# Rebalancing the masking of neighbour scores between the tensor, Pool and vector engines, with a new send schedule for the by-target tiles and a written-out tail

A Trainium2 kernel in raw Bass, reviewed for correctness before it was run.

## The reference

~~~python
import numpy as np
import jax
import jax.numpy as jnp
def _softmax(x, axis=-1):
    return jax.nn.softmax(x, axis=axis)
def _gelu(x):
    return jax.nn.gelu(x, approximate=True)
def _silu(x):
    return jax.nn.silu(x)
def _sigmoid(x):
    return jax.nn.sigmoid(x)
def _layernorm(x, axis=-1, eps=1e-05):
    m = jnp.mean(x, axis=axis, keepdims=True)
    v = jnp.var(x, axis=axis, keepdims=True)
    return (x - m) / jnp.sqrt(v + eps)
def _scatter_add(tgt, idx, src, axis=0):
    return tgt.at[idx].add(src)
def _segment_sum(src, seg, n):
    return jax.ops.segment_sum(src, seg, n)
kernel_name = 'mk_adj_preln_d1_adj_r2_3db841'
def setup_inputs(seed: int=0):
    np.random.seed(seed)
    _w = jnp.asarray
    def _rec_inputs():
        import jax
        import jax.numpy as jnp
        _gk = jax.random.key(seed)
        x = -0.001547 + 1.001 * jax.random.normal(jax.random.fold_in(_gk, 1), (512, 128), jnp.float32)
        _a = jax.random.bernoulli(jax.random.fold_in(_gk, 2), 0.00390625, (512, 512))
        _a = jnp.logical_or(_a, jnp.swapaxes(_a, -1, -2))
        _a = jnp.logical_or(_a, jnp.eye(512, dtype=bool))
        adj = _a.astype(jnp.int32)
        return (x, adj)
    x, adj = _rec_inputs()
    def _L0_gnn_setup():
        import jax, jax.numpy as jnp
        import numpy as np
        BT, BN, D, H = (512, 512, 128, 8)
        DH = D // H
        key = jax.random.key(seed)
        ks = jax.random.split(key, 16)
        s = 1.0 / np.sqrt(D)
        return {'h_target': jax.random.normal(ks[0], (BT, D), jnp.float32), 'h_neigh': jax.random.normal(ks[1], (BN, D), jnp.float32), 'adjacency': jax.random.randint(ks[2], (BT, BN), 0, 2, jnp.int32), 'edge_types': jax.random.randint(ks[3], (BT, BN), 0, 2, jnp.int32), 'Wq': jax.random.normal(ks[4], (D, D), jnp.float32) * s, 'bq': jnp.zeros((D,), jnp.float32), 'Wk': jax.random.normal(ks[5], (D, D), jnp.float32) * s, 'bk': jnp.zeros((D,), jnp.float32), 'Wv': jax.random.normal(ks[6], (D, D), jnp.float32) * s, 'bv': jnp.zeros((D,), jnp.float32), 'Wo': jax.random.normal(ks[7], (D, D), jnp.float32) * s, 'bo': jnp.zeros((D,), jnp.float32), 'E': jax.random.normal(ks[8], (2, D), jnp.float32)}
    _L0_gnn_all = _L0_gnn_setup()
    _L0_gnn_in = {k: v for k, v in _L0_gnn_all.items() if k in ('h_neigh', 'Wq', 'bq', 'Wk', 'bk', 'Wv', 'bv', 'Wo', 'bo', 'E')}
    del _L0_gnn_all
    return {'x': x, 'adj': adj, 'L0_gnn_h_neigh': _L0_gnn_in['h_neigh'], 'L0_gnn_Wq': _L0_gnn_in['Wq'], 'L0_gnn_bq': _L0_gnn_in['bq'], 'L0_gnn_Wk': _L0_gnn_in['Wk'], 'L0_gnn_bk': _L0_gnn_in['bk'], 'L0_gnn_Wv': _L0_gnn_in['Wv'], 'L0_gnn_bv': _L0_gnn_in['bv'], 'L0_gnn_Wo': _L0_gnn_in['Wo'], 'L0_gnn_bo': _L0_gnn_in['bo'], 'L0_gnn_E': _L0_gnn_in['E']}
def reference(x, adj, L0_gnn_h_neigh, L0_gnn_Wq, L0_gnn_bq, L0_gnn_Wk, L0_gnn_bk, L0_gnn_Wv, L0_gnn_bv, L0_gnn_Wo, L0_gnn_bo, L0_gnn_E):
    import jax
    import jax.numpy as jnp
    def _L0_gnn_ref(h_target, h_neigh, adjacency, edge_types, Wq, bq, Wk, bk, Wv, bv, Wo, bo, E):
        import jax, jax.numpy as jnp
        import numpy as np
        BT, BN, D, H = (512, 512, 128, 8)
        DH = D // H
        Bt, d = h_target.shape
        Bn = h_neigh.shape[0]
        msg = h_neigh[None, :, :] + E[edge_types]
        q = (h_target @ Wq.T + bq).reshape(Bt, H, DH)
        k = (msg @ Wk.T + bk).reshape(Bt, Bn, H, DH)
        v = (msg @ Wv.T + bv).reshape(Bt, Bn, H, DH)
        scores = jnp.einsum('bhd,bnhd->bhn', q, k) / np.sqrt(DH).astype(np.float32)
        mask = adjacency[:, None, :] == 0
        scores = jnp.where(mask, jnp.float32(-1000000000.0), scores)
        attn = jax.nn.softmax(scores, axis=-1)
        attn = jnp.where(mask, jnp.float32(0.0), attn)
        out = jnp.einsum('bhn,bnhd->bhd', attn, v).reshape(Bt, d)
        return out @ Wo.T + bo
    h = jnp.maximum(_layernorm(x, axis=-1), 0.0)
    x = x + _L0_gnn_ref(h, L0_gnn_h_neigh, adj, adj, L0_gnn_Wq, L0_gnn_bq, L0_gnn_Wk, L0_gnn_bk, L0_gnn_Wv, L0_gnn_bv, L0_gnn_Wo, L0_gnn_bo, L0_gnn_E)
    return x
_drawn_inputs = setup_inputs
def setup_inputs(seed=0):
    import zlib
    import numpy as np
    out = dict(_drawn_inputs(seed))
    spreads = {'L0_gnn_bq': (0.0, 0.368),
     'L0_gnn_bk': (0.0, 0.8),
     'L0_gnn_bv': (0.0, 0.1),
     'L0_gnn_bo': (0.0, 0.1)}
    factors = {}
    for name, (base, spread) in spreads.items():
        noise = np.random.default_rng([zlib.crc32(name.encode()), seed]).standard_normal(out[name].shape)
        drawn = base * np.exp(spread * noise) if base else spread * noise
        out[name] = jnp.asarray(drawn.astype(out[name].dtype))
    for name, factor in factors.items():
        out[name] = (out[name] * factor).astype(out[name].dtype)
    return out
~~~

## The kernel before

This version passed the check below.

~~~python
from contextlib import ExitStack
import concourse.bass as bass
from concourse import mybir
B, N, D, H = 512, 512, 128, 8
DH = D // H
P = 128
BT, NT = B // P, N // P
PARTS, SLOTS = 3, 6
SLOT_PARTS = {"q": (0, 0, 1, 1, 0, 2), "k": (0, 1, 0, 1, 2, 0)}
HOME = {"q": (0, 2, 5), "k": (0, 1, 4)}
SIDE = {"q": 0, "k": 1}
PAIR_ROWS = DH * SLOTS
MAX_ROWS = 2
STACK = PAIR_ROWS + MAX_ROWS
G = 2
HG = H // G
CT = P // HG
MASKED = -(2.0**30)
FLOOR = -(2.0**29)
TINY = 1e-30
EPS = 1e-5
A_BANKS = (0, 3, 4)
A_AHEAD = 8
B_BANKS = (1, 2, 6)
ACC_BANK, MAX_BANK, MISC_BANK = 5, 7, 4
K_BANK, Q_BANKS, HT_BANKS, V_BANK = 0, (1, 2), (3, 4), 5
PICK_BANK = {"k": 6, "q": 7}
WARM_BANK, FILL_BANK = 5, 2
POOL_TILE = 2
ORDER = [(h, t) for h in range(H - 2) for t in range(NT)] + [(h, t) for t in range(NT) for h in (H - 2, H - 1)]
AT = {tile: k for k, tile in enumerate(ORDER)}
ON_DVE = [(5, 0), (5, 2), (6, 0), (7, 0), (7, 1), (6, 2), (7, 2)]
LIVE_TILES = (1, 3)
ON_POOL = [(h, t) for h, t in ORDER if h < H - 2 and t in LIVE_TILES] + [(H - 2, 1)]
FIRST_PV_AT = (20, 21, 22, 23)
LAST_PV_AT = 29
def a_tiles_before(k):
    return min(H * BT, A_AHEAD + -(-(5 * (k + 1)) // 4))
def count_upto(tiles, tile):
    return tiles.index(tile) + 1
PIECES = ((0, 2), (2, BT - 2))
HALVES = 2
HB = B // HALVES
HT = BT // HALVES
TAIL_ACC, TAIL_SUMS, TAIL_SPREAD, TAIL_OUT = (0, 3), (4, 6), (1, 2), (5, 7)
WARM_UP = 10
KEEP_WARM = 1
def gnn_kernel(nc, x_in, adj_b, adj_n, pack_k, pack_w, bias_rows, out):
    f32, bf16, i32 = mybir.dt.float32, mybir.dt.bfloat16, mybir.dt.int32
    ACT = mybir.ActivationFunctionType
    ALU = mybir.AluOpType
    ctx = ExitStack()
    with ctx:
        def sb(name, shape, dt=f32):
            return ctx.enter_context(nc.sbuf_tensor(name, shape, dt))
        def sem(name):
            return ctx.enter_context(nc.semaphore(name))
        xt = sb("xt", [P, BT, D])
        xn = sb("xn", [P, BT, D])
        stats = sb("stats", [P, BT, 6])
        mean_var = sb("mean_var", [P, BT, 2])
        std = sb("std", [P, BT])
        rstd = sb("rstd", [P, BT])
        eps = sb("eps", [P, 1])
        warm = sb("warm", [P, 1])
        warm2 = sb("warm2", [P, 1])
        hT = sb("hT", [P, B])
        pk = sb("pk", [P, N + D + 4])
        hnT, wkT = pk[:, 0:N], pk[:, N:N + D]
        bq_col, bk_col, e1_col = (pk[:, N + D + i:N + D + i + 1] for i in range(3))
        pw = sb("pw", [P, 4 * D])
        wqT, wvT = pw[:, 0:D], pw[:, D:2 * D]
        brow = sb("brow", [P, 2 * D])
        bv_row, bo_row = brow[:, 0:D], brow[:, D:2 * D]
        msgT = sb("msgT", [P, N])
        split = sb("split", [P, SLOTS, 2, B], bf16)
        stack = sb("stack", [P, H, 2, B], bf16)
        adj_b_sb = sb("adj_b_sb", [P, BT * N], i32)
        adj_n_sb = sb("adj_n_sb", [P, NT * B], i32)
        mask_b = sb("mask_b", [P, BT, N], bf16)
        mask_n = sb("mask_n", [P, NT, B], bf16)
        V = sb("V", [P, NT, H, CT])
        masked_scores = sb("masked_scores", [P, len(A_BANKS), N], bf16)
        live = sb("live", [P, len(LIVE_TILES), B], i32)
        masked_n = sb("masked_n", [P, len(ON_DVE), B])
        row_max = sb("row_max", [P, H, BT])
        max_parts = sb("max_parts", [P, H, BT, MAX_ROWS], bf16)
        prob = sb("prob", [P, H, NT, B])
        ident = sb("ident", [P, P])
        ident16 = sb("ident16", [P, P], bf16)
        minus16 = sb("minus16", [P, P], bf16)
        ones = sb("ones", [P, 512], bf16)
        pick = {"q": sb("q_pick", [P, PARTS, PAIR_ROWS], bf16), "k": sb("k_pick", [P, PARTS, PAIR_ROWS], bf16)}
        pick_sum = sb("pick_sum", [P, HG])
        U = sb("U", [P, G, B])
        recip = sb("recip", [P, G, BT * HG])
        tiny = sb("tiny", [P, 1])
        ctxT = sb("ctxT", [P, G, B])
        resid = sb("resid", [P, BT, D])
        y = sb("y", [P, BT, D])
        ps = ctx.enter_context(nc.psum_tensor("ps", [P, 8, 512], f32))
        x_loaded, pk_loaded, pw_loaded, rows_loaded = (
            sem("x_loaded"), sem("pk_loaded"), sem("pw_loaded"), sem("rows_loaded"))
        adj_b_loaded, adj_n_loaded, ones_loaded = sem("adj_b_loaded"), sem("adj_n_loaded"), sem("ones_loaded")
        stacked = [sem(f"stacked{h}") for h in range(H)]
        stored = [sem(f"stored{i}") for i in range(HALVES)]
        eps_set, idents_zero, idents_ready, pick_ready, v_ones = (
            sem("eps_set"), sem("idents_zero"), sem("idents_ready"), sem("pick_ready"), sem("v_ones"))
        msg_ready, stats_ready, mean_ready, std_ready, rstd_ready, xn_ready = (
            sem("msg_ready"), sem("stats_ready"), sem("mean_ready"), sem("std_ready"), sem("rstd_ready"),
            sem("xn_ready"))
        xT_ready = [sem(f"xT_ready{i}") for i in range(HALVES)]
        hT_ready = [sem(f"hT_ready{i}") for i in range(HALVES)]
        k_projected, k_part_ready, k_part_taken, k_copied = (
            sem("k_projected"), sem("k_part_ready"), sem("k_part_taken"), sem("k_copied"))
        q_projected = [sem(f"q_projected{i}") for i in range(HALVES)]
        q_part_ready = [sem(f"q_part_ready{i}") for i in range(HALVES)]
        q_part_taken = [sem(f"q_part_taken{i}") for i in range(HALVES)]
        q_copied = sem("q_copied")
        picked = {"q": sem("q_picked"), "k": sem("k_picked")}
        pick_placed = {"q": sem("q_pick_placed"), "k": sem("k_pick_placed")}
        ones_set, picks_zero, picks_set = sem("ones_set"), sem("picks_zero"), sem("picks_set")
        v_projected, v_ready = sem("v_projected"), sem("v_ready")
        mask_b_ready, mask_n_ready, mask_b_pool_ready, last_mask_n_ready = (
            sem("mask_b_ready"), sem("mask_n_ready"), sem("mask_b_pool_ready"), sem("last_mask_n_ready"))
        live_ready, cut_done = sem("live_ready"), sem("cut_done")
        masked_ready = sem("masked_ready")
        scores_b, max_found, high_ready, max_split, max_turned, max_placed = (
            sem("scores_b"), sem("max_found"), sem("high_ready"), sem("max_split"), sem("max_turned"),
            sem("max_placed"))
        scores_n, exp_done, pv_done, u_ready = sem("scores_n"), sem("exp_done"), sem("pv_done"), sem("u_ready")
        sums_turned, tiny_ready, recip_ready, recip_spread, ctx_ready = (
            sem("sums_turned"), sem("tiny_ready"), sem("recip_ready"), sem("recip_spread"), sem("ctx_ready"))
        out_projected, resid_ready, y_ready = sem("out_projected"), sem("resid_ready"), sem("y_ready")
        block = ctx.enter_context(nc.Block())
        @block.sync
        def _(sp):
            sp.dma_start(xt[:, :, :], x_in).then_inc(x_loaded, 16)
            sp.dma_start(pw[:, :], pack_w).then_inc(pw_loaded, 16)
            sp.dma_start(brow[:, :], bias_rows.to_broadcast([P, 2 * D])).then_inc(rows_loaded, 16)
            sp.wait_ge(ones_set, 1)
            sp.dma_start(stack[PAIR_ROWS:STACK, :, SIDE["k"], :],
                         ones[0:MAX_ROWS, :].rearrange("p (h n) -> p h n", h=1).to_broadcast([MAX_ROWS, H, N])
                         ).then_inc(ones_loaded, 16)
            sp.wait_ge(k_part_ready, PARTS)
            sp.wait_ge(k_copied, 2)
            for i in range(HALVES):
                sp.wait_ge(q_part_ready[i], PARTS)
            sp.wait_ge(q_copied, 2)
            for h in range(1, H):
                sp.dma_start(stack[0:PAIR_ROWS, h, :, :], split[h:P:H, :, :, :]).then_inc(stacked[h], 16)
            sp.wait_ge(y_ready, 1)
            sp.dma_start(out[:, 0:PIECES[0][1] * D], y[:, 0:PIECES[0][1], :]).then_inc(stored[0], 16)
            sp.wait_ge(stored[0], 16)
        @block.gpsimd
        def _(pool):
            nc.gpsimd.memset(eps[:, :], EPS).then_inc(eps_set, 1)
            nc.gpsimd.memset(ident16[:, :], 0.0)
            nc.gpsimd.memset(ident[:, :], 0.0)
            nc.gpsimd.memset(minus16[:, :], 0.0)
            nc.gpsimd.memset(pick_sum[:, :], 0.0).then_inc(idents_zero, 1)
            pool.wait_ge(idents_zero, 1)
            for m, value in ((ident16, 1.0), (ident, 1.0), (minus16, -1.0)):
                nc.gpsimd.affine_select(out=m[:, :], in_=m[:, :], compare_op=ALU.not_equal, fill=value, base=0,
                                        pattern=[[-1, P]], channel_multiplier=1).then_inc(idents_ready, 1)
            nc.gpsimd.affine_select(out=pick_sum[:, :], in_=pick_sum[:, :], compare_op=ALU.not_equal, fill=1.0,
                                    base=-DH, pattern=[[-CT, HG]], channel_multiplier=1).then_inc(pick_ready, 1)
            nc.gpsimd.memset(V[:, :, :, :], 1.0).then_inc(v_ones, 1)
            nc.gpsimd.memset(tiny[:, :], TINY).then_inc(tiny_ready, 1)
            pool.wait_ge(tiny_ready, 1)
            for j in range(HG):
                nc.gpsimd.memset(tiny[j * CT:j * CT + DH, :], 0.0).then_inc(tiny_ready, 1)
            pool.wait_ge(tiny_ready, 1 + HG)
            pool.wait_ge(adj_b_loaded, 16)
            for t in range(POOL_TILE, BT):
                nc.gpsimd.tensor_scalar(mask_b[:, t, :], adj_b_sb[:, t * N:(t + 1) * N], 0.0, MASKED,
                                        ALU.is_equal, ALU.mult).then_inc(mask_b_pool_ready, 1)
            def split_max(h):
                pool.wait_ge(max_found, (h + 1) * BT)
                nc.gpsimd.tensor_copy(max_parts[:, h, :, 0], row_max[:, h, :]).then_inc(high_ready, 1)
                pool.wait_ge(high_ready, h + 1)
                nc.gpsimd.tensor_tensor(max_parts[:, h, :, 1], row_max[:, h, :], max_parts[:, h, :, 0],
                                        ALU.subtract).then_inc(max_split, 1)
            def cut(h, t):
                pool.wait_ge(exp_done, AT[h, t] + 1)
                bits = prob[:, h, t, :].bitcast(i32)
                nc.gpsimd.tensor_tensor(bits, bits, live[:, LIVE_TILES.index(t), :], ALU.mult).then_inc(cut_done, 1)
            pool.wait_ge(x_loaded, 16)
            pool.wait_ge(rows_loaded, 16)
            nc.gpsimd.tensor_tensor(resid[:, :, :], xt[:, :, :],
                                    bo_row.rearrange("p (t c) -> p t c", t=1).to_broadcast([P, BT, D]),
                                    ALU.add).then_inc(resid_ready, 1)
            split_max(0)
            split_max(1)
            pool.wait_ge(live_ready, 1)
            for h in range(H - 2):
                cut(h, 1)
                split_max(h + 2)
                cut(h, 3)
            cut(H - 2, 1)
        @block.scalar
        def _(act):
            act.dma_start(pk[:, :], pack_k).then_inc(pk_loaded, 16)
            act.dma_start(adj_b_sb[:, :], adj_b).then_inc(adj_b_loaded, 16)
            act.dma_start(adj_n_sb[:, :], adj_n).then_inc(adj_n_loaded, 16)
            act.wait_ge(eps_set, 1)
            nc.scalar.activation(warm[:, :], eps[:, :], ACT.Sqrt)
            act.wait_ge(pk_loaded, 16)
            nc.scalar.activation(msgT[:, :], hnT, ACT.Identity, bias=e1_col).then_inc(msg_ready, 1)
            act.wait_ge(mean_ready, 1)
            nc.scalar.activation(std[:, :], mean_var[:, :, 1], ACT.Sqrt, bias=eps[:, :]).then_inc(std_ready, 1)
            def take_k_part(n):
                if n == 0:
                    act.wait_ge(k_projected, 1)
                else:
                    act.wait_ge(k_part_taken, n)
                nc.scalar.activation(split[:, HOME["k"][n], SIDE["k"], :], ps[:, K_BANK, :], ACT.Identity,
                                     bias=bk_col).then_inc(k_part_ready, 1)
            def take_q_part(n):
                if n == 0:
                    act.wait_ge(q_projected[0], 1)
                else:
                    act.wait_ge(q_part_taken[0], n)
                nc.scalar.activation(split[:, HOME["q"][n], SIDE["q"], 0:HB], ps[:, Q_BANKS[0], 0:HB], ACT.Identity,
                                     bias=bq_col).then_inc(q_part_ready[0], 1)
            take_k_part(0)
            act.wait_ge(xT_ready[1], 1)
            nc.scalar.activation(hT[:, HB:B], ps[:, HT_BANKS[1], 0:HB], ACT.Relu).then_inc(hT_ready[1], 1)
            take_k_part(1)
            take_q_part(0)
            take_k_part(2)
            take_q_part(1)
            take_q_part(2)
            act.wait_ge(picked["k"], 1)
            nc.scalar.activation(stack[0:PAIR_ROWS, 0, SIDE["k"], :], ps[0:PAIR_ROWS, PICK_BANK["k"], :],
                                 ACT.Copy).then_inc(pick_placed["k"], 1)
            nc.scalar.activation(warm2[:, :], eps[:, :], ACT.Exp)
            def place_max(h):
                act.wait_ge(max_turned, h + 1)
                nc.scalar.activation(stack[PAIR_ROWS:STACK, h, SIDE["q"], :], ps[PAIR_ROWS:STACK, MAX_BANK, :],
                                     ACT.Copy).then_inc(max_placed, 1)
            place_max(0)
            for k, (h, t) in enumerate(ORDER):
                if k == FIRST_PV_AT[-1] + 4:
                    act.wait_ge(pv_done, 1)
                    act.wait_ge(tiny_ready, 1 + HG)
                    nc.scalar.activation(U[:, 0, :], ps[:, ACC_BANK, :], ACT.Identity,
                                         bias=tiny[:, :]).then_inc(u_ready, 1)
                if (h, t) in ON_DVE:
                    act.wait_ge(masked_ready, count_upto(ON_DVE, (h, t)))
                    scores = masked_n[:, ON_DVE.index((h, t)), :]
                else:
                    act.wait_ge(scores_n, k + 1)
                    scores = ps[:, B_BANKS[k % len(B_BANKS)], :]
                nc.scalar.activation(prob[:, h, t, :], scores, ACT.Exp, scale=DH ** -0.5).then_inc(exp_done, 1)
                if t == 1 and h < H - 2:
                    place_max(h + 1)
                if (h, t) == (H - 3, NT - 1):
                    place_max(H - 1)
            for i, (first, tiles) in enumerate(PIECES):
                act.wait_ge(pv_done, 2 + i)
                nc.scalar.activation(U[:, 1, first * P:(first + tiles) * P], ps[:, TAIL_ACC[i], 0:tiles * P],
                                     ACT.Identity, bias=tiny[:, :]).then_inc(u_ready, 1)
            act.wait_ge(y_ready, 2)
            act.dma_start(out[:, PIECES[1][0] * D:BT * D], y[:, PIECES[1][0]:BT, :]).then_inc(stored[1], 16)
            act.wait_ge(stored[1], 16)
        @block.vector
        def _(dve):
            nc.vector.memset(ones[:, :], 1.0).then_inc(ones_set, 1)
            nc.vector.memset(pick["q"][:, :, :], 0.0).then_inc(picks_zero, 1)
            nc.vector.memset(pick["k"][:, :, :], 0.0).then_inc(picks_zero, 1)
            dve.wait_ge(picks_zero, 2)
            dve.wait_ge(idents_ready, 1)
            head_0 = ident16[:, 0:D:H]
            for name in ("q", "k"):
                for slot in range(SLOTS):
                    last = nc.vector.tensor_copy(
                        pick[name][:, SLOT_PARTS[name][slot], slot:PAIR_ROWS:SLOTS], head_0)
            last.then_inc(picks_set, 1)
            dve.wait_ge(x_loaded, 16)
            for t in range(BT):
                last = nc.vector.bn_stats(stats[:, t, :], xt[:, t, :])
            last.then_inc(stats_ready, 1)
            dve.wait_ge(stats_ready, 1)
            for t in range(BT):
                last = nc.vector.bn_aggr(mean_var[:, t, :], stats[:, t, :])
            last.then_inc(mean_ready, 1)
            dve.wait_ge(std_ready, 1)
            nc.vector.reciprocal(rstd[:, :], std[:, :]).then_inc(rstd_ready, 1)
            dve.wait_ge(mean_ready, 1)
            dve.wait_ge(rstd_ready, 1)
            for t in range(BT):
                nc.vector.tensor_scalar(xn[:, t, :], xt[:, t, :], mean_var[:, t, 0:1], rstd[:, t:t + 1],
                                        ALU.subtract, ALU.mult).then_inc(xn_ready, 1)
            def copy_slots(name, n, ready):
                home = HOME[name][n]
                others = [s for s in range(SLOTS) if SLOT_PARTS[name][s] == n and s != home]
                step = 3 if len(others) > 1 else 1
                nc.vector.tensor_copy(
                    split[:, others[0]:others[-1] + 1:step, SIDE[name], :],
                    split[:, home:home + 1, SIDE[name], :].to_broadcast([P, len(others), B])).then_inc(ready, 1)
            def take_q_part(n):
                if n == 0:
                    dve.wait_ge(q_projected[1], 1)
                else:
                    dve.wait_ge(q_part_taken[1], n)
                nc.vector.tensor_scalar(split[:, HOME["q"][n], SIDE["q"], HB:B], ps[:, Q_BANKS[1], 0:HB], bq_col, None,
                                        ALU.add).then_inc(q_part_ready[1], 1)
            def make_mask_b(t):
                dve.wait_ge(adj_b_loaded, 16)
                nc.vector.tensor_scalar(mask_b[:, t, :], adj_b_sb[:, t * N:(t + 1) * N], 0.0, MASKED,
                                        ALU.is_equal, ALU.mult).then_inc(mask_b_ready, 1)
            dve.wait_ge(xT_ready[0], 1)
            nc.vector.tensor_scalar(hT[:, 0:HB], ps[:, HT_BANKS[0], 0:HB], 0.0, None, ALU.max).then_inc(hT_ready[0], 1)
            dve.wait_ge(k_part_ready, 1)
            copy_slots("k", 0, k_copied)
            take_q_part(0)
            dve.wait_ge(k_part_ready, 2)
            copy_slots("k", 1, k_copied)
            make_mask_b(0)
            take_q_part(1)
            dve.wait_ge(q_part_ready[0], 1)
            dve.wait_ge(q_part_ready[1], 1)
            copy_slots("q", 0, q_copied)
            take_q_part(2)
            dve.wait_ge(q_part_ready[0], 2)
            dve.wait_ge(q_part_ready[1], 2)
            copy_slots("q", 1, q_copied)
            make_mask_b(1)
            dve.wait_ge(picked["q"], 1)
            nc.vector.tensor_copy(stack[0:PAIR_ROWS, 0, SIDE["q"], :], ps[0:PAIR_ROWS, PICK_BANK["q"], :]).then_inc(
                pick_placed["q"], 1)
            dve.wait_ge(v_projected, 2)
            dve.wait_ge(v_ones, 1)
            dve.wait_ge(rows_loaded, 16)
            for t in range(NT):
                nc.vector.tensor_tensor(
                    V[:, t, :, 0:DH], ps[:, V_BANK, t * D:(t + 1) * D].rearrange("p (h d) -> p h d", h=H),
                    bv_row.rearrange("p (h d) -> p h d", h=H), ALU.add).then_inc(v_ready, 1)
            def find_max(h, t):
                k = h * BT + t
                if h == 0 and t >= POOL_TILE:
                    dve.wait_ge(mask_b_pool_ready, t + 1 - POOL_TILE)
                dve.wait_ge(scores_b, k + 1)
                nc.vector.tensor_tensor_reduce(
                    out=masked_scores[:, k % len(A_BANKS), :], in0=ps[:, A_BANKS[k % len(A_BANKS)], :], in1=mask_b[:, t, :],
                    scale=1.0, scalar=FLOOR, op0=ALU.add, op1=ALU.max,
                    accum_out=row_max[:, h, t:t + 1]).then_inc(max_found, 1)
            dve.wait_ge(mask_b_ready, POOL_TILE)
            for t in range(BT):
                find_max(0, t)
            dve.wait_ge(adj_n_loaded, 16)
            adj_tiles = adj_n_sb[:, :].rearrange("p (t b) -> p t b", b=B)
            nc.vector.tensor_scalar(mask_n[:, 0:NT:2, :], adj_tiles[:, 0:NT:2, :], 0.0, MASKED, ALU.is_equal,
                                    ALU.mult).then_inc(mask_n_ready, 1)
            nc.vector.tensor_scalar(live[:, :, :], adj_tiles[:, 1:NT:2, :], 0.0, None, ALU.not_equal).then_inc(
                live_ready, 1)
            for h in range(1, H):
                for t in range(BT):
                    find_max(h, t)
            def invert_sums(step, bank, g, first, tiles):
                at = slice(first * HG, (first + tiles) * HG)
                dve.wait_ge(sums_turned, step + 1)
                nc.vector.reciprocal(recip[:, g, at], ps[:, bank, at]).then_inc(recip_ready, 1)
            def normalise(step, bank, g, first, tiles):
                at = slice(first * P, (first + tiles) * P)
                dve.wait_ge(recip_spread, step + 1)
                nc.vector.tensor_tensor(ctxT[:, g, at], ps[:, bank, at], U[:, g, at], ALU.mult).then_inc(ctx_ready, 1)
            def mask_scores(h, t):
                k = AT[h, t]
                dve.wait_ge(scores_n, k + 1)
                nc.vector.tensor_tensor(masked_n[:, ON_DVE.index((h, t)), :], ps[:, B_BANKS[k % len(B_BANKS)], :],
                                        mask_n[:, t, :], ALU.add).then_inc(masked_ready, 1)
            nc.vector.tensor_scalar(mask_n[:, 1:NT:2, :], adj_tiles[:, 1:NT:2, :], 0.0, MASKED, ALU.is_equal,
                                    ALU.mult).then_inc(last_mask_n_ready, 1)
            dve.wait_ge(mask_n_ready, 1)
            dve.wait_ge(last_mask_n_ready, 1)
            for h, t in ON_DVE:
                mask_scores(h, t)
            invert_sums(0, MISC_BANK, 0, 0, BT)
            normalise(0, MISC_BANK, 0, 0, BT)
            invert_sums(1, TAIL_SUMS[0], 1, *PIECES[0])
            def finish(i):
                tiles = slice(PIECES[i][0], sum(PIECES[i]))
                dve.wait_ge(resid_ready, 1)
                dve.wait_ge(out_projected, 1 + i)
                nc.vector.tensor_tensor(y[:, tiles, :],
                                        ps[:, TAIL_OUT[i], :].rearrange("p (t c) -> p t c", t=BT)[:, tiles, :],
                                        resid[:, tiles, :], ALU.add).then_inc(y_ready, 1)
            normalise(1, TAIL_SPREAD[0], 1, *PIECES[0])
            invert_sums(2, TAIL_SUMS[1], 1, *PIECES[1])
            normalise(2, TAIL_SPREAD[1], 1, *PIECES[1])
            finish(0)
            finish(1)
        @block.tensor
        def _(pe):
            pe.wait_ge(ones_set, 1)
            for _ in range(WARM_UP):
                nc.tensor.matmul(ps[:, WARM_BANK, :], ones[:, 0:P], ones[:, :], start=True, stop=True)
            pe.wait_ge(msg_ready, 1)
            nc.tensor.matmul(ps[:, K_BANK, :], wkT, msgT[:, :], start=True, stop=False,
                             skip_group_check=True).then_inc(k_projected, 1)
            pe.wait_ge(idents_ready, 3)
            for i in range(HALVES):
                for t in range(HT * i, HT * (i + 1)):
                    pe.wait_ge(xn_ready, t + 1)
                    last = nc.tensor.transpose(ps[:, HT_BANKS[i], (t % HT) * P:(t % HT + 1) * P], xn[:, t, :],
                                               ident[:, :])
                last.then_inc(xT_ready[i], 1)
            def take_k_away(n):
                pe.wait_ge(k_part_ready, n + 1)
                nc.tensor.matmul(ps[:, K_BANK, :], minus16[:, :], split[:, HOME["k"][n], SIDE["k"], :], start=False,
                                 stop=n == PARTS - 2, skip_group_check=True).then_inc(k_part_taken, 1)
            def take_q_away(n):
                for i in range(HALVES):
                    pe.wait_ge(q_part_ready[i], n + 1)
                    nc.tensor.matmul(ps[:, Q_BANKS[i], 0:HB], minus16[:, :],
                                     split[:, HOME["q"][n], SIDE["q"], i * HB:(i + 1) * HB], start=False,
                                     stop=n == PARTS - 2, skip_group_check=True).then_inc(q_part_taken[i], 1)
            def pick_head_0(name):
                for n in range(PARTS):
                    last = nc.tensor.matmul(ps[0:PAIR_ROWS, PICK_BANK[name], :], pick[name][:, n, :],
                                            split[:, HOME[name][n], SIDE[name], :], start=n == 0, stop=n == PARTS - 1)
                last.then_inc(picked[name], 1)
            def project_v(tiles):
                for t in tiles:
                    last = nc.tensor.matmul(ps[:, V_BANK, t * D:(t + 1) * D], msgT[:, t * P:(t + 1) * P], wvT,
                                            start=True, stop=True)
                last.then_inc(v_projected, 1)
            take_k_away(0)
            pe.wait_ge(pw_loaded, 16)
            for i in range(HALVES):
                pe.wait_ge(hT_ready[i], 1)
                nc.tensor.matmul(ps[:, Q_BANKS[i], 0:HB], wqT, hT[:, i * HB:(i + 1) * HB], start=True, stop=False,
                                 skip_group_check=True).then_inc(q_projected[i], 1)
            take_k_away(1)
            project_v((0, 1))
            take_q_away(0)
            project_v((2, 3))
            pe.wait_ge(picks_set, 1)
            pe.wait_ge(k_part_ready, PARTS)
            take_q_away(1)
            pick_head_0("k")
            for i in range(HALVES):
                pe.wait_ge(q_part_ready[i], PARTS)
            pick_head_0("q")
            def score_by_target(h, t):
                k = h * BT + t
                if t == 0 and h >= 1:
                    pe.wait_ge(stacked[h], 16)
                if k >= len(A_BANKS):
                    pe.wait_ge(max_found, k + 1 - len(A_BANKS))
                nc.tensor.matmul(ps[:, A_BANKS[k % len(A_BANKS)], :], stack[0:PAIR_ROWS, h, SIDE["q"], t * P:(t + 1) * P],
                                 stack[0:PAIR_ROWS, h, SIDE["k"], :], start=True, stop=True).then_inc(scores_b, 1)
            def turn_max(h):
                pe.wait_ge(max_split, h + 1)
                if h >= 1:
                    pe.wait_ge(max_placed, h)
                for t in range(BT):
                    last = nc.tensor.matmul(ps[PAIR_ROWS:STACK, MAX_BANK, t * P:(t + 1) * P], max_parts[:, h, t, :],
                                            minus16[:, :], start=True, stop=True)
                last.then_inc(max_turned, 1)
            def score_by_neighbour(h, t):
                k = AT[h, t]
                bank = ps[:, B_BANKS[k % len(B_BANKS)], :]
                if k >= len(B_BANKS):
                    before = ORDER[k - len(B_BANKS)]
                    if before in ON_DVE:
                        pe.wait_ge(masked_ready, count_upto(ON_DVE, before))
                    else:
                        pe.wait_ge(exp_done, AT[before] + 1)
                mask_added = (h, t) not in ON_POOL and (h, t) not in ON_DVE
                if mask_added:
                    if k == 0:
                        pe.wait_ge(mask_n_ready, 1)
                    if t == NT - 1:
                        pe.wait_ge(last_mask_n_ready, 1)
                    nc.tensor.matmul(bank, ident16[:, :], mask_n[:, t, :], start=True, stop=False)
                if t == 0:
                    pe.wait_ge(max_placed, h + 1)
                nc.tensor.matmul(bank, stack[0:STACK, h, SIDE["k"], t * P:(t + 1) * P], stack[0:STACK, h, SIDE["q"], :],
                                 start=not mask_added, stop=True).then_inc(scores_n, 1)
            def wait_for_prob(g, t):
                heads = range(g * HG, (g + 1) * HG)
                pe.wait_ge(exp_done, max(AT[h, t] for h in heads) + 1)
                cuts = [count_upto(ON_POOL, (h, t)) for h in heads if (h, t) in ON_POOL]
                if cuts:
                    pe.wait_ge(cut_done, max(cuts))
            def first_product_with_v(t):
                wait_for_prob(0, t)
                for j in range(HG):
                    last = nc.tensor.matmul(ps[j * CT:(j + 1) * CT, ACC_BANK, :], V[:, t, j, :], prob[:, j, t, :],
                                            start=t == 0, stop=t == NT - 1, tile_position=(0, j * CT))
                if t == NT - 1:
                    last.then_inc(pv_done, 1)
            def last_product_with_v(i, t):
                wait_for_prob(1, t)
                first, tiles = PIECES[i]
                for j in range(HG):
                    last = nc.tensor.matmul(ps[j * CT:(j + 1) * CT, TAIL_ACC[i], 0:tiles * P], V[:, t, HG + j, :],
                                            prob[:, HG + j, t, first * P:(first + tiles) * P], start=t == 0,
                                            stop=t == NT - 1, tile_position=(0, j * CT))
                if t == NT - 1:
                    last.then_inc(pv_done, 1)
            def turn_sums(step, bank, g, first, tiles):
                pe.wait_ge(u_ready, step + 1)
                for t in range(first, first + tiles):
                    last = nc.tensor.matmul(ps[:, bank, t * HG:(t + 1) * HG], U[:, g, t * P:(t + 1) * P],
                                            pick_sum[:, :], start=True, stop=True)
                last.then_inc(sums_turned, 1)
            def spread_recip(step, bank, g, first, tiles):
                pe.wait_ge(recip_ready, step + 1)
                for t in range(first, first + tiles):
                    for j in range(HG):
                        last = nc.tensor.matmul(
                            ps[j * CT:(j + 1) * CT, bank, t * P:(t + 1) * P],
                            recip[:, g, t * HG + j:t * HG + j + 1].to_broadcast([P, CT]), ident[:, :],
                            start=True, stop=True, tile_position=(0, j * CT))
                last.then_inc(recip_spread, 1)
            def project_out(i, g):
                pe.wait_ge(ctx_ready, 1 if g == 0 else 2 + i)
                first, tiles = PIECES[i]
                for t in range(first, first + tiles):
                    last = nc.tensor.matmul(ps[:, TAIL_OUT[i], t * D:(t + 1) * D], ctxT[:, g, t * P:(t + 1) * P],
                                            pw[:, (2 + g) * D:(3 + g) * D], start=g == 0 and t == first, stop=g == G - 1,
                                            skip_group_check=True)
                if g == G - 1:
                    last.then_inc(out_projected, 1)
            pe.wait_ge(pick_placed["k"], 1)
            pe.wait_ge(pick_placed["q"], 1)
            for k in range(A_AHEAD):
                score_by_target(k // BT, k % BT)
                if k == BT + 2:
                    turn_max(0)
                for _ in range(KEEP_WARM):
                    nc.tensor.matmul(ps[:, FILL_BANK, :], ident16[:, :], ones[:, :], start=True, stop=True)
            pe.wait_ge(ones_loaded, 16)
            pe.wait_ge(pick_ready, 1)
            pe.wait_ge(v_ready, NT)
            sent = A_AHEAD
            for k, (h, t) in enumerate(ORDER):
                while sent < a_tiles_before(k):
                    score_by_target(sent // BT, sent % BT)
                    sent += 1
                score_by_neighbour(h, t)
                if t == NT - 2 and h < H - 2:
                    turn_max(h + 1)
                if (h, t) == (H - 3, NT - 1):
                    turn_max(H - 1)
                if k in FIRST_PV_AT:
                    first_product_with_v(FIRST_PV_AT.index(k))
                if k == LAST_PV_AT - 1:
                    turn_sums(0, MISC_BANK, 0, 0, BT)
                if k == LAST_PV_AT:
                    pe.wait_ge(max_found, H * BT)
                    last_product_with_v(0, 0)
                    last_product_with_v(1, 0)
            for t in range(1, NT - 1):
                for i in range(len(PIECES)):
                    last_product_with_v(i, t)
                if t == 1:
                    spread_recip(0, MISC_BANK, 0, 0, BT)
            pe.wait_ge(max_placed, H)
            project_out(0, 0)
            project_out(1, 0)
            last_product_with_v(0, NT - 1)
            last_product_with_v(1, NT - 1)
            turn_sums(1, TAIL_SUMS[0], 1, *PIECES[0])
            spread_recip(1, TAIL_SPREAD[0], 1, *PIECES[0])
            turn_sums(2, TAIL_SUMS[1], 1, *PIECES[1])
            spread_recip(2, TAIL_SPREAD[1], 1, *PIECES[1])
            project_out(0, 1)
            project_out(1, 1)
def kernel(x, adj, L0_gnn_h_neigh, L0_gnn_Wq, L0_gnn_bq, L0_gnn_Wk, L0_gnn_bk, L0_gnn_Wv, L0_gnn_bv, L0_gnn_Wo,
           L0_gnn_bo, L0_gnn_E):
    import numpy as np
    import concourse.bacc as bacc
    from concourse.bass_utils import run_bass_kernel_spmd
    x, adj, hn = np.asarray(x), np.asarray(adj), np.asarray(L0_gnn_h_neigh)
    Wq, Wk, Wv, Wo = (np.asarray(w) for w in (L0_gnn_Wq, L0_gnn_Wk, L0_gnn_Wv, L0_gnn_Wo))
    bq, bk, bv, bo = (np.asarray(b) for b in (L0_gnn_bq, L0_gnn_bk, L0_gnn_bv, L0_gnn_bo))
    E = np.asarray(L0_gnn_E)
    def by_dim(w):
        return w.reshape(H, DH, -1).transpose(1, 0, 2).reshape(D, -1)
    wo = np.zeros((G, HG, CT, D), Wo.dtype)
    wo[:, :, :DH] = Wo.T.reshape(G, HG, DH, D)
    cols = [by_dim(bq), by_dim(bk), E[1][:, None], np.zeros((D, 1), E.dtype)]
    arrays = {
        "x_dram": x.reshape(P, BT * D),
        "adj_b_dram": adj.reshape(P, BT * N),
        "adj_n_dram": adj.reshape(P, BT, NT, P).transpose(3, 2, 1, 0).reshape(P, NT * B),
        "pack_k_dram": np.concatenate([hn.T, by_dim(Wk).T, *cols], axis=1),
        "pack_w_dram": np.concatenate([by_dim(Wq).T, Wv.T, *wo.reshape(G, P, D)], axis=1),
        "bias_rows_dram": np.concatenate([bv, bo])[None],
    }
    arrays = {n: np.ascontiguousarray(a) for n, a in arrays.items()}
    nc = bacc.Bacc("TRN2", target_bir_lowering=False, num_devices=1)
    args = [nc.dram_tensor(n, a.shape, mybir.dt.from_np(a.dtype), kind="ExternalInput").ap() for n, a in arrays.items()]
    out = nc.dram_tensor("out_dram", (P, BT * D), mybir.dt.float32, kind="ExternalOutput").ap()
    gnn_kernel(nc, *args, out)
    r = run_bass_kernel_spmd(nc, [arrays], core_ids=[0])
    return r.results[0]["out_dram"].reshape(B, D)
~~~

## The change

The change redistributes the mask work of the 32 neighbour-score tiles. Nine tiles are cut on Pool, the last ten of `ORDER` are masked on the vector engine, and the rest get the mask added by a matmul. Pool now builds mask tiles 0 and 2, the vector engine builds tiles 3 and 1 at quieter moments, and the copy of V with its bias moves later. By-target score tiles are sent ahead at a gentler rate of 17 per 16 neighbour tiles. The loop on the tensor engine stops at tile 22, and the remaining tiles, products with V and tail steps are written out by hand so that they interleave as wanted.

~~~diff
--- before.py
+++ after.py
@@ -28,15 +28,14 @@
 WARM_BANK, FILL_BANK = 5, 2
 POOL_TILE = 2
 ORDER = [(h, t) for h in range(H - 2) for t in range(NT)] + [(h, t) for t in range(NT) for h in (H - 2, H - 1)]
 AT = {tile: k for k, tile in enumerate(ORDER)}
-ON_DVE = [(5, 0), (5, 2), (6, 0), (7, 0), (7, 1), (6, 2), (7, 2)]
 LIVE_TILES = (1, 3)
-ON_POOL = [(h, t) for h, t in ORDER if h < H - 2 and t in LIVE_TILES] + [(H - 2, 1)]
-FIRST_PV_AT = (20, 21, 22, 23)
-LAST_PV_AT = 29
+ON_POOL = [(0, 1), (0, 3), (1, 1), (2, 1), (2, 3), (3, 1), (4, 1), (4, 3), (5, 1)]
+ON_DVE = ORDER[22:]
+ON_PE = [tile for tile in ORDER if tile not in ON_POOL and tile not in ON_DVE]
 def a_tiles_before(k):
-    return min(H * BT, A_AHEAD + -(-(5 * (k + 1)) // 4))
+    return min(H * BT, A_AHEAD + (17 * (k + 1)) // 16)
 def count_upto(tiles, tile):
     return tiles.index(tile) + 1
 PIECES = ((0, 2), (2, BT - 2))
 HALVES = 2
@@ -120,10 +119,10 @@
         picked = {"q": sem("q_picked"), "k": sem("k_picked")}
         pick_placed = {"q": sem("q_pick_placed"), "k": sem("k_pick_placed")}
         ones_set, picks_zero, picks_set = sem("ones_set"), sem("picks_zero"), sem("picks_set")
         v_projected, v_ready = sem("v_projected"), sem("v_ready")
-        mask_b_ready, mask_n_ready, mask_b_pool_ready, last_mask_n_ready = (
-            sem("mask_b_ready"), sem("mask_n_ready"), sem("mask_b_pool_ready"), sem("last_mask_n_ready"))
+        mask_b_ready, mask_b_pool_ready, mask_n_pool_ready, mask_n_dve_ready = (
+            sem("mask_b_ready"), sem("mask_b_pool_ready"), sem("mask_n_pool_ready"), sem("mask_n_dve_ready"))
         live_ready, cut_done = sem("live_ready"), sem("cut_done")
         masked_ready = sem("masked_ready")
         scores_b, max_found, high_ready, max_split, max_turned, max_placed = (
             sem("scores_b"), sem("max_found"), sem("high_ready"), sem("max_split"), sem("max_turned"),
@@ -174,8 +173,12 @@
             pool.wait_ge(adj_b_loaded, 16)
             for t in range(POOL_TILE, BT):
                 nc.gpsimd.tensor_scalar(mask_b[:, t, :], adj_b_sb[:, t * N:(t + 1) * N], 0.0, MASKED,
                                         ALU.is_equal, ALU.mult).then_inc(mask_b_pool_ready, 1)
+            pool.wait_ge(adj_n_loaded, 16)
+            for t in (0, 2):
+                nc.gpsimd.tensor_scalar(mask_n[:, t, :], adj_n_sb[:, t * B:(t + 1) * B], 0.0, MASKED,
+                                        ALU.is_equal, ALU.mult).then_inc(mask_n_pool_ready, 1)
             def split_max(h):
                 pool.wait_ge(max_found, (h + 1) * BT)
                 nc.gpsimd.tensor_copy(max_parts[:, h, :, 0], row_max[:, h, :]).then_inc(high_ready, 1)
                 pool.wait_ge(high_ready, h + 1)
@@ -184,21 +187,31 @@
             def cut(h, t):
                 pool.wait_ge(exp_done, AT[h, t] + 1)
                 bits = prob[:, h, t, :].bitcast(i32)
                 nc.gpsimd.tensor_tensor(bits, bits, live[:, LIVE_TILES.index(t), :], ALU.mult).then_inc(cut_done, 1)
+            split_max(0)
+            split_max(1)
+            pool.wait_ge(live_ready, 1)
+            cut(0, 1)
+            split_max(2)
+            cut(0, 3)
+            cut(1, 1)
+            split_max(3)
+            cut(2, 1)
+            split_max(4)
+            cut(2, 3)
+            cut(3, 1)
+            split_max(5)
+            cut(4, 1)
+            split_max(6)
+            split_max(7)
+            cut(4, 3)
+            cut(5, 1)
             pool.wait_ge(x_loaded, 16)
             pool.wait_ge(rows_loaded, 16)
             nc.gpsimd.tensor_tensor(resid[:, :, :], xt[:, :, :],
                                     bo_row.rearrange("p (t c) -> p t c", t=1).to_broadcast([P, BT, D]),
                                     ALU.add).then_inc(resid_ready, 1)
-            split_max(0)
-            split_max(1)
-            pool.wait_ge(live_ready, 1)
-            for h in range(H - 2):
-                cut(h, 1)
-                split_max(h + 2)
-                cut(h, 3)
-            cut(H - 2, 1)
         @block.scalar
         def _(act):
             act.dma_start(pk[:, :], pack_k).then_inc(pk_loaded, 16)
             act.dma_start(adj_b_sb[:, :], adj_b).then_inc(adj_b_loaded, 16)
@@ -239,25 +252,29 @@
                 act.wait_ge(max_turned, h + 1)
                 nc.scalar.activation(stack[PAIR_ROWS:STACK, h, SIDE["q"], :], ps[PAIR_ROWS:STACK, MAX_BANK, :],
                                      ACT.Copy).then_inc(max_placed, 1)
             place_max(0)
-            for k, (h, t) in enumerate(ORDER):
-                if k == FIRST_PV_AT[-1] + 4:
-                    act.wait_ge(pv_done, 1)
-                    act.wait_ge(tiny_ready, 1 + HG)
-                    nc.scalar.activation(U[:, 0, :], ps[:, ACC_BANK, :], ACT.Identity,
-                                         bias=tiny[:, :]).then_inc(u_ready, 1)
-                if (h, t) in ON_DVE:
-                    act.wait_ge(masked_ready, count_upto(ON_DVE, (h, t)))
-                    scores = masked_n[:, ON_DVE.index((h, t)), :]
-                else:
-                    act.wait_ge(scores_n, k + 1)
-                    scores = ps[:, B_BANKS[k % len(B_BANKS)], :]
-                nc.scalar.activation(prob[:, h, t, :], scores, ACT.Exp, scale=DH ** -0.5).then_inc(exp_done, 1)
-                if t == 1 and h < H - 2:
-                    place_max(h + 1)
-                if (h, t) == (H - 3, NT - 1):
-                    place_max(H - 1)
+            def exponentials(first, last):
+                for k in range(first, last + 1):
+                    h, t = ORDER[k]
+                    if (h, t) in ON_DVE:
+                        act.wait_ge(masked_ready, count_upto(ON_DVE, (h, t)))
+                        scores = masked_n[:, ON_DVE.index((h, t)), :]
+                    else:
+                        act.wait_ge(scores_n, k + 1)
+                        scores = ps[:, B_BANKS[k % len(B_BANKS)], :]
+                    nc.scalar.activation(prob[:, h, t, :], scores, ACT.Exp, scale=DH ** -0.5).then_inc(exp_done, 1)
+                    if k < 20 and t == 1:
+                        place_max(h + 1)
+            exponentials(0, 21)
+            place_max(6)
+            exponentials(22, 23)
+            place_max(7)
+            exponentials(24, 26)
+            act.wait_ge(pv_done, 1)
+            act.wait_ge(tiny_ready, 1 + HG)
+            nc.scalar.activation(U[:, 0, :], ps[:, ACC_BANK, :], ACT.Identity, bias=tiny[:, :]).then_inc(u_ready, 1)
+            exponentials(27, 31)
             for i, (first, tiles) in enumerate(PIECES):
                 act.wait_ge(pv_done, 2 + i)
                 nc.scalar.activation(U[:, 1, first * P:(first + tiles) * P], ps[:, TAIL_ACC[i], 0:tiles * P],
                                      ACT.Identity, bias=tiny[:, :]).then_inc(u_ready, 1)
@@ -329,15 +346,8 @@
             make_mask_b(1)
             dve.wait_ge(picked["q"], 1)
             nc.vector.tensor_copy(stack[0:PAIR_ROWS, 0, SIDE["q"], :], ps[0:PAIR_ROWS, PICK_BANK["q"], :]).then_inc(
                 pick_placed["q"], 1)
-            dve.wait_ge(v_projected, 2)
-            dve.wait_ge(v_ones, 1)
-            dve.wait_ge(rows_loaded, 16)
-            for t in range(NT):
-                nc.vector.tensor_tensor(
-                    V[:, t, :, 0:DH], ps[:, V_BANK, t * D:(t + 1) * D].rearrange("p (h d) -> p h d", h=H),
-                    bv_row.rearrange("p (h d) -> p h d", h=H), ALU.add).then_inc(v_ready, 1)
             def find_max(h, t):
                 k = h * BT + t
                 if h == 0 and t >= POOL_TILE:
                     dve.wait_ge(mask_b_pool_ready, t + 1 - POOL_TILE)
@@ -346,17 +356,30 @@
                     out=masked_scores[:, k % len(A_BANKS), :], in0=ps[:, A_BANKS[k % len(A_BANKS)], :], in1=mask_b[:, t, :],
                     scale=1.0, scalar=FLOOR, op0=ALU.add, op1=ALU.max,
                     accum_out=row_max[:, h, t:t + 1]).then_inc(max_found, 1)
             dve.wait_ge(mask_b_ready, POOL_TILE)
+            adj_tiles = adj_n_sb[:, :].rearrange("p (t b) -> p t b", b=B)
+            def make_mask_n(t):
+                nc.vector.tensor_scalar(mask_n[:, t, :], adj_tiles[:, t, :], 0.0, MASKED, ALU.is_equal,
+                                        ALU.mult).then_inc(mask_n_dve_ready, 1)
             for t in range(BT):
                 find_max(0, t)
             dve.wait_ge(adj_n_loaded, 16)
-            adj_tiles = adj_n_sb[:, :].rearrange("p (t b) -> p t b", b=B)
-            nc.vector.tensor_scalar(mask_n[:, 0:NT:2, :], adj_tiles[:, 0:NT:2, :], 0.0, MASKED, ALU.is_equal,
-                                    ALU.mult).then_inc(mask_n_ready, 1)
             nc.vector.tensor_scalar(live[:, :, :], adj_tiles[:, 1:NT:2, :], 0.0, None, ALU.not_equal).then_inc(
                 live_ready, 1)
-            for h in range(1, H):
+            for t in range(BT):
+                find_max(1, t)
+            make_mask_n(3)
+            for t in range(BT):
+                find_max(2, t)
+            dve.wait_ge(v_projected, 2)
+            dve.wait_ge(v_ones, 1)
+            dve.wait_ge(rows_loaded, 16)
+            for t in range(NT):
+                nc.vector.tensor_tensor(
+                    V[:, t, :, 0:DH], ps[:, V_BANK, t * D:(t + 1) * D].rearrange("p (h d) -> p h d", h=H),
+                    bv_row.rearrange("p (h d) -> p h d", h=H), ALU.add).then_inc(v_ready, 1)
+            for h in range(3, H):
                 for t in range(BT):
                     find_max(h, t)
             def invert_sums(step, bank, g, first, tiles):
                 at = slice(first * HG, (first + tiles) * HG)
@@ -370,15 +393,16 @@
                 k = AT[h, t]
                 dve.wait_ge(scores_n, k + 1)
                 nc.vector.tensor_tensor(masked_n[:, ON_DVE.index((h, t)), :], ps[:, B_BANKS[k % len(B_BANKS)], :],
                                         mask_n[:, t, :], ALU.add).then_inc(masked_ready, 1)
-            nc.vector.tensor_scalar(mask_n[:, 1:NT:2, :], adj_tiles[:, 1:NT:2, :], 0.0, MASKED, ALU.is_equal,
-                                    ALU.mult).then_inc(last_mask_n_ready, 1)
-            dve.wait_ge(mask_n_ready, 1)
-            dve.wait_ge(last_mask_n_ready, 1)
-            for h, t in ON_DVE:
+            make_mask_n(1)
+            dve.wait_ge(mask_n_dve_ready, 2)
+            dve.wait_ge(mask_n_pool_ready, 2)
+            for h, t in ON_DVE[:7]:
                 mask_scores(h, t)
             invert_sums(0, MISC_BANK, 0, 0, BT)
+            for h, t in ON_DVE[7:]:
+                mask_scores(h, t)
             normalise(0, MISC_BANK, 0, 0, BT)
             invert_sums(1, TAIL_SUMS[0], 1, *PIECES[0])
             def finish(i):
                 tiles = slice(PIECES[i][0], sum(PIECES[i]))
@@ -459,28 +483,27 @@
                 for t in range(BT):
                     last = nc.tensor.matmul(ps[PAIR_ROWS:STACK, MAX_BANK, t * P:(t + 1) * P], max_parts[:, h, t, :],
                                             minus16[:, :], start=True, stop=True)
                 last.then_inc(max_turned, 1)
-            def score_by_neighbour(h, t):
-                k = AT[h, t]
+            def score_by_neighbour(k):
+                h, t = ORDER[k]
                 bank = ps[:, B_BANKS[k % len(B_BANKS)], :]
                 if k >= len(B_BANKS):
                     before = ORDER[k - len(B_BANKS)]
                     if before in ON_DVE:
                         pe.wait_ge(masked_ready, count_upto(ON_DVE, before))
                     else:
                         pe.wait_ge(exp_done, AT[before] + 1)
-                mask_added = (h, t) not in ON_POOL and (h, t) not in ON_DVE
-                if mask_added:
-                    if k == 0:
-                        pe.wait_ge(mask_n_ready, 1)
-                    if t == NT - 1:
-                        pe.wait_ge(last_mask_n_ready, 1)
+                if (h, t) in ON_PE:
+                    if h == 0:
+                        pe.wait_ge(mask_n_pool_ready, t // 2 + 1)
+                    elif t == NT - 1:
+                        pe.wait_ge(mask_n_dve_ready, 1)
                     nc.tensor.matmul(bank, ident16[:, :], mask_n[:, t, :], start=True, stop=False)
                 if t == 0:
                     pe.wait_ge(max_placed, h + 1)
                 nc.tensor.matmul(bank, stack[0:STACK, h, SIDE["k"], t * P:(t + 1) * P], stack[0:STACK, h, SIDE["q"], :],
-                                 start=not mask_added, stop=True).then_inc(scores_n, 1)
+                                 start=(h, t) not in ON_PE, stop=True).then_inc(scores_n, 1)
             def wait_for_prob(g, t):
                 heads = range(g * HG, (g + 1) * HG)
                 pe.wait_ge(exp_done, max(AT[h, t] for h in heads) + 1)
                 cuts = [count_upto(ON_POOL, (h, t)) for h in heads if (h, t) in ON_POOL]
@@ -535,37 +558,47 @@
                 for _ in range(KEEP_WARM):
                     nc.tensor.matmul(ps[:, FILL_BANK, :], ident16[:, :], ones[:, :], start=True, stop=True)
             pe.wait_ge(ones_loaded, 16)
             pe.wait_ge(pick_ready, 1)
-            pe.wait_ge(v_ready, NT)
             sent = A_AHEAD
-            for k, (h, t) in enumerate(ORDER):
+            for k in range(22):
                 while sent < a_tiles_before(k):
                     score_by_target(sent // BT, sent % BT)
                     sent += 1
-                score_by_neighbour(h, t)
-                if t == NT - 2 and h < H - 2:
-                    turn_max(h + 1)
-                if (h, t) == (H - 3, NT - 1):
-                    turn_max(H - 1)
-                if k in FIRST_PV_AT:
-                    first_product_with_v(FIRST_PV_AT.index(k))
-                if k == LAST_PV_AT - 1:
-                    turn_sums(0, MISC_BANK, 0, 0, BT)
-                if k == LAST_PV_AT:
-                    pe.wait_ge(max_found, H * BT)
-                    last_product_with_v(0, 0)
-                    last_product_with_v(1, 0)
-            for t in range(1, NT - 1):
-                for i in range(len(PIECES)):
-                    last_product_with_v(i, t)
-                if t == 1:
-                    spread_recip(0, MISC_BANK, 0, 0, BT)
+                score_by_neighbour(k)
+                if k < 20 and k % NT == NT - 2:
+                    turn_max(k // NT + 1)
+            score_by_neighbour(22)
+            pe.wait_ge(v_ready, NT)
+            first_product_with_v(0)
+            turn_max(6)
+            score_by_neighbour(23)
+            first_product_with_v(1)
+            score_by_neighbour(24)
+            first_product_with_v(2)
+            turn_max(7)
+            first_product_with_v(3)
+            score_by_neighbour(25)
+            score_by_neighbour(26)
+            score_by_neighbour(27)
+            pe.wait_ge(max_found, H * BT)
+            last_product_with_v(0, 0)
+            last_product_with_v(1, 0)
+            turn_sums(0, MISC_BANK, 0, 0, BT)
+            score_by_neighbour(28)
+            score_by_neighbour(29)
+            last_product_with_v(0, 1)
+            last_product_with_v(1, 1)
+            score_by_neighbour(30)
+            score_by_neighbour(31)
+            spread_recip(0, MISC_BANK, 0, 0, BT)
+            last_product_with_v(0, 2)
+            last_product_with_v(1, 2)
             pe.wait_ge(max_placed, H)
             project_out(0, 0)
             project_out(1, 0)
-            last_product_with_v(0, NT - 1)
-            last_product_with_v(1, NT - 1)
+            last_product_with_v(0, 3)
+            last_product_with_v(1, 3)
             turn_sums(1, TAIL_SUMS[0], 1, *PIECES[0])
             spread_recip(1, TAIL_SPREAD[0], 1, *PIECES[0])
             turn_sums(2, TAIL_SUMS[1], 1, *PIECES[1])
             spread_recip(2, TAIL_SPREAD[1], 1, *PIECES[1])
~~~

## The check

The check is the build for the chip, then a run in the instruction-level simulator with its race detector on. The run must end, and the outputs must be finite and agree with the reference within bounds. The ways it can end:

A. it passes
B. a data race: two accesses to the same memory (SBUF, PSUM or DRAM) that nothing orders, a PSUM bank conflict among them
C. a semaphore race: a wait that different increments can meet, or an increment or clear that is not ordered with a wait and can change what the wait sees
D. deadlock or hang: instructions wait on each other for ever, whether the build finds the cycle, the simulator stops, or the run times out
E. NaN or inf turns up in an output or on the way
F. wrong values: finite, but they differ from the reference by more than the check allows
G. a read of memory that was never written or still holds another tile's data, or an access out of bounds
H. the build refuses the kernel: no space, an operand or instruction that the hardware rules do not allow, or a check of the builder such as low-precision accumulation
I. the chip stops the program with an error

## The review, before the run

**By-target tiles sent against tiles awaited (least trust).** `score_by_target` is the only source of `scores_b`, one increment per call. The warm phase sends `A_AHEAD` = 8 tiles.

All further sends sit in `while sent < a_tiles_before(k)`, and the enclosing loop is now `for k in range(22)`. The bound is `min(H * BT, A_AHEAD + (17 * (k + 1)) // 16)`.
- k = 0 gives 9.
- k = 15 gives 8 + 272 // 16 = 25.
- k = 20 gives 8 + 357 // 16 = 30.
- k = 21 gives 8 + 374 // 16 = 8 + 23 = 31.

The loop ends with `sent` at 31, so tiles 0 to 30 are sent. The written-out tail calls `score_by_neighbour(22)` to `(31)` but never `score_by_target`. Tile 31, which is (7, 3), is never computed. The old formula reached 32 by k = 19, and its loop covered all 32 values of k.

The consumers still want 32:
- DVE: `find_max(7, 3)` runs `dve.wait_ge(scores_b, k + 1)` with k = 31. It waits for 32 and the semaphore stops at 31.
- Pool: `split_max(7)` waits for `max_found` ≥ 32, which stays at 31.
- PE: `turn_max(7)` waits for `max_split` ≥ 8, which stays at 7. PE stops there, before its own `pe.wait_ge(max_found, H * BT)`.
- ACT: tile 22 is (5, 2), in `ON_DVE`, so it waits for `masked_ready` ≥ 1. `mask_scores` comes after every `find_max` on DVE.

All four compute engines block, and the sync queue waits for `y_ready`. Nothing can add the missing increment.

**Does anything fail earlier?**
- `mask_n`: Pool writes tiles 0 and 2. PE waits `mask_n_pool_ready` ≥ `t // 2 + 1` at (0,0) and (0,2), both in `ON_PE`. Later even tiles follow those waits in PE order. Tile 3 is DVE's first increment, and (1,3) and (3,3) wait for `mask_n_dve_ready` ≥ 1. Tile 1 is read only by DVE, after a wait for 2. Safe.
- Bank 5: projected V stays there longer. No A, B, MAX or FILL bank is 5, and `pe.wait_ge(v_ready, NT)` precedes `first_product_with_v(0)` into `ACC_BANK`. Safe.
- `V`: DVE writes it after `v_ones`, and PE reads it after `v_ready`. Safe.
- Pool cuts: the call order matches `ON_POOL`. The `cut_done` thresholds are 6 for group 0 t=1, 5 for t=3, 9 for group 1 t=1 and 8 for t=3. Safe.
- B banks: reuse waits on the consumer of tile k−3, through `exp_done` or `masked_ready`. Safe.
- A banks: reuse still waits for `max_found` ≥ k − 2. Safe.
- Maxima for heads 1 to 6: `turn_max(1..5)` follows k = 2, 6, 10, 14, 18. Tiles sent by then are 11, 15, 19, 23 and 28, against 8, 12, 16, 20 and 24 needed. `turn_max(6)` needs 28 and 31 were sent. Pool's preceding cuts need only exponentials already finished. No earlier cycle.
- Space: `masked_n` grows from 14 to 20 KiB per partition. The total is about 176 KiB, below the roughly 208 KiB usable that the Trainium skill's SBUF page gives. Semaphore count is unchanged.

**The tail, if it were reached.** `mask_scores` for the first seven DVE tiles ends at k = 28. PE sends that after `turn_sums(0, ...)`, so `invert_sums(0, ...)` placed next is consistent. Banks 0, 3 and 4 are reused only after `max_found` 32. The use of bank 4 as `TAIL_SUMS[0]` follows `ctx_ready` in `project_out(0, 0)`. `resid` is guarded by `resid_ready`. No race shows there.

**Numerics.** The mask value and the additive, multiplicative and PE forms are unchanged, so no new error source appears.

Chances: A 2%, B 2%, C 1%, D 92%, E 0.5%, F 0.5%, G 0.5%, H 1%, I 0.5%.

Forecast: D

## The result

The version deadlocked.

~~~text
DeadlockException: Deadlock detected!
simulate(): machine quiescent with 18 timeline(s) still parked — deadlock:
  core 0 I-150: parked on SemWait { wait: SyncWait { sync_type: semaphore, id: 160, ant_name: Some("max_found"), wait_mode: sem_ge_imm, wait_value: Some(32), wait_reg: None }, receive_overhead_ns: 35 }
  core 0 I-152: parked on DeviceAcquire { device: Engine { engine: Pool, component: WAIT_STAGE }, role: OTHER, parts: DeviceParts { mask: 65535, mode: 0 } }
  core 0 I-154: parked on DeviceAcquire { device: Engine { engine: Pool, component: WAIT_STAGE }, role: OTHER, parts: DeviceParts { mask: 65535, mode: 0 } }
  core 0 I-156: parked on DeviceAcquire { device: Engine { engine: Pool, component: WAIT_STAGE }, role: OTHER, parts: DeviceParts { mask: 65535, mode: 0 } }
  core 0 I-158: parked on DeviceAcquire { device: Engine { engine: Pool, component: WAIT_STAGE }, role: OTHER, parts: DeviceParts { mask: 65535, mode: 0 } }
  core 0 I-247: parked on SemWait { wait: SyncWait { sync_type: semaphore, id: 158, ant_name: Some("masked_ready"), wait_mode: sem_ge_imm, wait_value: Some(1), wait_reg: None }, receive_overhead_ns: 8 }
  core 0 I-249: parked on DeviceAcquire { device: Engine { engine: Activation, component: WAIT_STAGE }, role: OTHER, parts: DeviceParts { mask: 65535, mode: 0 } }
  core 0 I-251: parked on DeviceAcquire { device: Engine { engine: Activation, component: WAIT_STAGE }, role: OTHER, parts: DeviceParts { mask: 65535, mode: 0 } }
  core 0 I-253: parked on DeviceAcquire { device: Engine { engine: Activation, component: WAIT_STAGE }, role: OTHER, parts: DeviceParts { mask: 65535, mode: 0 } }
  core 0 I-255: parked on DeviceAcquire { device: Engine { engine: Activation, component: WAIT_STAGE }, role: OTHER, parts: DeviceParts { mask: 65535, mode: 0 } }
  core 0 I-257: parked on DeviceAcquire { device: Engine { engine: Activation, component: WAIT_STAGE }, role: OTHER, parts: DeviceParts { mask: 65535, mode: 0 } }
  core 0 I-259: parked on DeviceAcquire { device: Engine { engine: Activation, component: WAIT_STAGE }, role: OTHER, parts: DeviceParts { mask: 65535, mode: 0 } }
  core 0 I-415: parked on SemWait { wait: SyncWait { sync_type: semaphore, id: 159, ant_name: Some("scores_b"), wait_mode: sem_ge_imm, wait_value: Some(32), wait_reg: None }, receive_overhead_ns: 7 }
  core 0 I-416: parked on DeviceAcquire { device: Engine { engine: DVE, component: WAIT_STAGE }, role: OTHER, parts: DeviceParts { mask: 65535, mode: 0 } }
[cut]
~~~

## The repair

A later version passed the same check. Against the failing version:

~~~diff
--- before.py
+++ after.py
@@ -34,7 +34,7 @@
 ON_DVE = ORDER[22:]
 ON_PE = [tile for tile in ORDER if tile not in ON_POOL and tile not in ON_DVE]
 def a_tiles_before(k):
-    return min(H * BT, A_AHEAD + (17 * (k + 1)) // 16)
+    return min(H * BT, A_AHEAD + (12 * (k + 1)) // 11)
 def count_upto(tiles, tile):
     return tiles.index(tile) + 1
 PIECES = ((0, 2), (2, BT - 2))
~~~

## Why

**The fault.** The by-target score tiles are sent only by `score_by_target`, which adds one to `scores_b` per call. Eight (`A_AHEAD`) go out in the warm phase. All others come from `while sent < a_tiles_before(k)`, inside a loop the change shortened to `for k in range(22)`. The same change slowed the rate to `A_AHEAD + (17 * (k + 1)) // 16`.

On the last trip, k = 21, the bound is 8 + 374 // 16 = 8 + 23 = 31. Tiles 0 to 30 are sent. The written-out tail after the loop calls `score_by_neighbour`, the V products and `turn_max`, but never `score_by_target`. No matmul is issued for by-target tile 31, (7, 3). The earlier kernel looped over all 32 values of k, and its formula reached 32 inside that loop.

**How the message comes about.** This is a missing increment with others waiting behind it, not a ring of waits.

- DVE: the last call of `for h in range(3, H)` is `find_max(7, 3)`, where `dve.wait_ge(scores_b, k + 1)` asks for 32. The semaphore stops at 31. The tool shows `scores_b` with `wait_value: Some(32)`. Every `mask_scores` call comes later in DVE order, so `masked_ready` stays 0 and `max_found` stays 31.
- Pool: `split_max(7)` follows `split_max(6)` and waits for `max_found` ≥ 32. The tool shows that wait.
- ACT: `exponentials(22, 23)` follows `place_max(6)`. Tile 22 is the first of `ON_DVE`, so ACT waits for `masked_ready` ≥ 1. The tool shows that wait.
- PE: by the code it passes `score_by_neighbour(24)` and `first_product_with_v(2)`, then stops in `turn_max(7)`, which waits for `max_split` ≥ 8. Pool would raise that only after its blocked wait. The printed part of the log is cut before any PE line, so this stop is read from the code.

The remaining parked entries shown are `DeviceAcquire` waits for an engine's `WAIT_STAGE`, which fits instructions queued behind these waits.

**The repair.** One line changes: `A_AHEAD + (12 * (k + 1)) // 11`. At k = 20 it gives 8 + 252 // 11 = 30, and at k = 21 it gives 8 + 264 // 11 = 32. The last trip sends tiles 30 and 31, `scores_b` reaches 32, and the chain on DVE, Pool, ACT and PE is released. This cures the fault, since the missing matmul is now issued; no wait is loosened. The later version passed the same check with only this line changed. The new Pool and DVE mask split, the order of cuts, the later V copy and the hand-written tail are therefore not causes, apart from the tail having no sends of its own.

The repair hits 32 exactly on the last trip and states nowhere that it must. Sending whatever is left straight after the loop, `while sent < H * BT`, would remove that dependence on the rate (not run).

**Not settled.** The printed part of the log does not show where PE and the sync queue stopped. No run compares the speed of the two rates.

## On a chip

It would hang on the chip as well, because DVE waits for a 32nd increment that no instruction in the program makes. This rests on the code and on the Trainium skill's "Debugging Trainium Hangs", which names unsatisfiable semaphore waits as a cause of kernel hangs; no chip run is shown.

## The review in hindsight

The review was right in both letter and cause. The deciding step was to evaluate the send bound on the last trip of the shortened loop, "k = 21 gives 8 + 374 // 16 = 8 + 23 = 31", and then to search the written-out tail for a further `score_by_target` call. Together they show that tile 31 does not exist, where reading either change alone shows nothing odd: the slower rate would still reach 32 over 32 trips, and the old rate reached 32 well within 22.

It then followed the missing increment to each engine's first blocked wait. `scores_b` at 32 on DVE, `max_found` at 32 on Pool and `masked_ready` at 1 on ACT all stand in the tool's list. Its check that `turn_max(1)` to `turn_max(6)` have enough tiles also mattered, since it showed that none of those calls blocks sooner for want of by-target tiles. The PE stop in `turn_max(7)` agrees with the code but is not in the printed log. No real flaw was found in the argument.

## What to carry to other kernels

When a loop that also feeds a side stream is shortened or peeled, evaluate the feed's bound at the new last trip and compare it with the total the consumers wait for. Check that the peeled part still issues whatever remains. A pacing formula with integer division can fall one short, and a single missing increment is enough to park every engine whose work follows from it.
